# Hand-synchronised five-engine kernel for the GroupNorm/resampling-conv, causal-attention and expert-choice FFN block, with one PSUM slot for each drain engine

A Trainium2 kernel in raw Bass, reviewed for correctness before it was run.

## The reference

~~~python
import numpy as np
import jax
import jax.numpy as jnp
def _softmax(x, axis=-1):
    return jax.nn.softmax(x, axis=axis)
def _gelu(x):
    return jax.nn.gelu(x, approximate=True)
def _silu(x):
    return jax.nn.silu(x)
def _sigmoid(x):
    return jax.nn.sigmoid(x)
def _layernorm(x, axis=-1, eps=1e-05):
    m = jnp.mean(x, axis=axis, keepdims=True)
    v = jnp.var(x, axis=axis, keepdims=True)
    return (x - m) / jnp.sqrt(v + eps)
def _scatter_add(tgt, idx, src, axis=0):
    return tgt.at[idx].add(src)
def _segment_sum(src, seg, n):
    return jax.ops.segment_sum(src, seg, n)
kernel_name = 'mk_conv_attn_hybrid_d2_conv_nhwc128_r4_d35eea'
def setup_inputs(seed: int=0):
    np.random.seed(seed)
    _w = jnp.asarray
    def _rec_inputs():
        import jax
        import jax.numpy as jnp
        _gk = jax.random.key(seed)
        x = 0.0001032 + 1 * jax.random.normal(jax.random.fold_in(_gk, 1), (16, 32, 32, 32), jnp.float32)
        return x
    x = _rec_inputs()
    def _L0_conv_setup():
        import jax, jax.numpy as jnp
        import numpy as np
        IN_SIZE = 32
        OUT_SIZE = 32
        FILTER_SIZE = 6
        UP_FACTOR = 2
        DN_FACTOR = 2
        SLOPE = 0.2
        GAIN = float(np.sqrt(2.0))
        def _firwin_kaiser(numtaps, cutoff, width, fs):
            nyq = 0.5 * fs
            atten = 2.285 * (numtaps - 1) * np.pi * (width / nyq) + 7.95
            if atten > 50:
                beta = 0.1102 * (atten - 8.7)
            elif atten > 21:
                beta = 0.5842 * (atten - 21) ** 0.4 + 0.07886 * (atten - 21)
            else:
                beta = 0.0
            c = cutoff / nyq
            alpha = 0.5 * (numtaps - 1)
            m = np.arange(numtaps) - alpha
            h = c * np.sinc(c * m)
            h *= np.kaiser(numtaps, beta)
            h /= h.sum()
            return h.astype(np.float32)
        def _make_filter(size, factor):
            taps = FILTER_SIZE * factor
            f1d = _firwin_kaiser(taps, size / 2.0001, size, size)
            f2d = np.outer(f1d, f1d)[None, None]
            return jnp.asarray(f2d, dtype=jnp.float32)
        def _conv_same(x, f):
            k = f.shape[-1]
            pl = (k - 1) // 2
            pr = k - 1 - pl
            return jax.lax.conv_general_dilated(x, f, (1, 1), [(pl, pr), (pl, pr)])
        key = jax.random.key(seed)
        x = jax.random.normal(key, (16, 32, IN_SIZE, IN_SIZE), dtype=jnp.float32)
        bias = jnp.zeros((1, 32, 1, 1), dtype=jnp.float32)
        up_filter = _make_filter(IN_SIZE, UP_FACTOR)
        dn_filter = _make_filter(OUT_SIZE, DN_FACTOR)
        return {'x': x, 'bias': bias, 'up_filter': up_filter, 'dn_filter': dn_filter}
    _L0_conv_all = _L0_conv_setup()
    _L0_conv_in = {k: v for k, v in _L0_conv_all.items() if k in ('bias', 'up_filter', 'dn_filter')}
    del _L0_conv_all
    def _L1_attn_setup():
        import jax, jax.numpy as jnp
        import numpy as np
        B, S, D = (4, 1024, 32)
        key = jax.random.key(seed)
        kx, kq, kk, kv = jax.random.split(key, 4)
        x = jax.random.normal(kx, (B, S, D), dtype=jnp.float32)
        Wq = jax.random.normal(kq, (D, D), dtype=jnp.float32) * (1.0 / np.sqrt(D))
        Wk = jax.random.normal(kk, (D, D), dtype=jnp.float32) * (1.0 / np.sqrt(D))
        Wv = jax.random.normal(kv, (D, D), dtype=jnp.float32) * (1.0 / np.sqrt(D))
        return {'x': x, 'Wq': Wq, 'Wk': Wk, 'Wv': Wv}
    _L1_attn_all = _L1_attn_setup()
    _L1_attn_in = {k: v for k, v in _L1_attn_all.items() if k in ('Wq', 'Wk', 'Wv')}
    del _L1_attn_all
    def _L1_ffn_setup():
        import jax, jax.numpy as jnp
        import numpy as np
        B, S, D, E, H, O, K = (128, 512, 32, 16, 128, 32, 8)
        key = jax.random.key(seed)
        k0, k1, k2, k3 = jax.random.split(key, 4)
        x = jax.random.normal(k0, (B, S, D), dtype=jnp.float32)
        gate_w = jax.random.normal(k1, (E, D), dtype=jnp.float32) * (1.0 / np.sqrt(D))
        gate_b = jnp.zeros((E,), dtype=jnp.float32)
        weight1 = jax.random.uniform(k2, (E, D + 1, H), dtype=jnp.float32, minval=-1.0, maxval=1.0) * (1.0 / np.sqrt(D + 1))
        weight2 = jax.random.uniform(k3, (E, H + 1, O), dtype=jnp.float32, minval=-1.0, maxval=1.0) * (1.0 / np.sqrt(H + 1))
        return {'x': x, 'gate_w': gate_w, 'gate_b': gate_b, 'weight1': weight1, 'weight2': weight2}
    _L1_ffn_all = _L1_ffn_setup()
    _L1_ffn_in = {k: v for k, v in _L1_ffn_all.items() if k in ('gate_w', 'gate_b', 'weight1', 'weight2')}
    del _L1_ffn_all
    return {'x': x, 'L0_conv_bias': _L0_conv_in['bias'], 'L0_conv_up_filter': _L0_conv_in['up_filter'], 'L0_conv_dn_filter': _L0_conv_in['dn_filter'], 'L1_attn_Wq': _L1_attn_in['Wq'], 'L1_attn_Wk': _L1_attn_in['Wk'], 'L1_attn_Wv': _L1_attn_in['Wv'], 'L1_ffn_gate_w': _L1_ffn_in['gate_w'], 'L1_ffn_gate_b': _L1_ffn_in['gate_b'], 'L1_ffn_weight1': _L1_ffn_in['weight1'], 'L1_ffn_weight2': _L1_ffn_in['weight2']}
def reference(x, L0_conv_bias, L0_conv_up_filter, L0_conv_dn_filter, L1_attn_Wq, L1_attn_Wk, L1_attn_Wv, L1_ffn_gate_w, L1_ffn_gate_b, L1_ffn_weight1, L1_ffn_weight2):
    import jax
    import jax.numpy as jnp
    def _L0_conv_ref(x, bias, up_filter, dn_filter):
        import jax, jax.numpy as jnp
        import numpy as np
        IN_SIZE = 32
        OUT_SIZE = 32
        FILTER_SIZE = 6
        UP_FACTOR = 2
        DN_FACTOR = 2
        SLOPE = 0.2
        GAIN = float(np.sqrt(2.0))
        def _firwin_kaiser(numtaps, cutoff, width, fs):
            nyq = 0.5 * fs
            atten = 2.285 * (numtaps - 1) * np.pi * (width / nyq) + 7.95
            if atten > 50:
                beta = 0.1102 * (atten - 8.7)
            elif atten > 21:
                beta = 0.5842 * (atten - 21) ** 0.4 + 0.07886 * (atten - 21)
            else:
                beta = 0.0
            c = cutoff / nyq
            alpha = 0.5 * (numtaps - 1)
            m = np.arange(numtaps) - alpha
            h = c * np.sinc(c * m)
            h *= np.kaiser(numtaps, beta)
            h /= h.sum()
            return h.astype(np.float32)
        def _make_filter(size, factor):
            taps = FILTER_SIZE * factor
            f1d = _firwin_kaiser(taps, size / 2.0001, size, size)
            f2d = np.outer(f1d, f1d)[None, None]
            return jnp.asarray(f2d, dtype=jnp.float32)
        def _conv_same(x, f):
            k = f.shape[-1]
            pl = (k - 1) // 2
            pr = k - 1 - pl
            return jax.lax.conv_general_dilated(x, f, (1, 1), [(pl, pr), (pl, pr)])
        B, C, H, W = x.shape
        x = x + bias
        x = x.reshape(B * C, 1, H, W)
        x = jnp.repeat(jnp.repeat(x, UP_FACTOR, axis=2), UP_FACTOR, axis=3)
        x = _conv_same(x, up_filter)
        x = jax.nn.leaky_relu(x, negative_slope=SLOPE) * GAIN
        x = _conv_same(x, dn_filter)
        x = x[:, :, ::DN_FACTOR, ::DN_FACTOR]
        return x.reshape(B, C, OUT_SIZE, OUT_SIZE)
    def _L1_attn_ref(x, Wq, Wk, Wv):
        import jax, jax.numpy as jnp
        import numpy as np
        B, S, D = (4, 1024, 32)
        b, s, d = x.shape
        q = jnp.einsum('bsd,ed->bse', x, Wq)
        k = jnp.einsum('bsd,ed->bse', x, Wk)
        v = jnp.einsum('bsd,ed->bse', x, Wv)
        scores = jnp.einsum('bqd,bkd->bqk', q, k) / jnp.sqrt(jnp.float32(d))
        causal = jnp.tril(jnp.ones((s, s), dtype=bool))
        scores = jnp.where(causal, scores, jnp.float32(-jnp.inf))
        weights = jax.nn.softmax(scores.astype(jnp.float32), axis=-1)
        out = jnp.einsum('bqk,bkd->bqd', weights, v)
        return out
    def _L1_ffn_ref(x, gate_w, gate_b, weight1, weight2):
        import jax, jax.numpy as jnp
        import numpy as np
        B, S, D, E, H, O, K = (128, 512, 32, 16, 128, 32, 8)
        Bn, Sn, Dn = x.shape
        logits = jnp.einsum('bsd,ed->bse', x, gate_w) + gate_b
        probs = jax.nn.softmax(logits, axis=1)
        vals, idx = jax.lax.top_k(probs.transpose(0, 2, 1), K)
        topv = vals.transpose(0, 2, 1)
        topi = idx.transpose(0, 2, 1)
        flat_idx = topi.reshape(Bn, K * E)
        gathered = jnp.take_along_axis(x, flat_idx[:, :, None], axis=1)
        gathered = gathered.reshape(Bn, K, E, Dn)
        pooled = jnp.einsum('bked,bke->bed', gathered, topv)
        ones = jnp.ones((E, Bn, 1), dtype=x.dtype)
        h = jnp.concatenate([pooled.transpose(1, 0, 2), ones], axis=-1)
        h = jax.nn.gelu(jnp.einsum('ebd,edh->ebh', h, weight1), approximate=False)
        h = jnp.concatenate([h, ones], axis=-1)
        out = jnp.einsum('ebh,eho->ebo', h, weight2)
        out = out.transpose(1, 0, 2)
        weighted = jnp.einsum('beo,bke->bkeo', out, topv).reshape(Bn, K * E, O)
        outputs = jnp.zeros((Bn, Sn, O), dtype=x.dtype)
        outputs = outputs.at[jnp.arange(Bn)[:, None], flat_idx].add(weighted)
        return outputs
    def _gn(v, G=32, eps=1e-05):
        B_, H_, W_, C_ = v.shape
        g = v.reshape(B_, H_, W_, G, C_ // G)
        m = jnp.mean(g, axis=(1, 2, 4), keepdims=True)
        s = jnp.var(g, axis=(1, 2, 4), keepdims=True)
        return ((g - m) / jnp.sqrt(s + eps)).reshape(v.shape)
    def _ln_c(v, eps=1e-06):
        m = jnp.mean(v, axis=-1, keepdims=True)
        s = jnp.var(v, axis=-1, keepdims=True)
        return (v - m) / jnp.sqrt(s + eps)
    def _ln_t(v, eps=1e-05):
        m = jnp.mean(v, axis=-1, keepdims=True)
        s = jnp.var(v, axis=-1, keepdims=True)
        return (v - m) / jnp.sqrt(s + eps)
    def _to_tokens(v):
        B_, H_, W_, C_ = v.shape
        return v.reshape(B_, H_ * W_, C_)
    def _from_tokens(t, like):
        return t.reshape(like.shape)
    x = x + _L0_conv_ref(_gn(x), L0_conv_bias, L0_conv_up_filter, L0_conv_dn_filter)
    t = _to_tokens(x)
    t = t + _L1_attn_ref(_ln_t(t), L1_attn_Wq, L1_attn_Wk, L1_attn_Wv)
    t = t + _L1_ffn_ref(_ln_t(t), L1_ffn_gate_w, L1_ffn_gate_b, L1_ffn_weight1, L1_ffn_weight2)
    x = _from_tokens(t, x)
    return x
_drawn_inputs = setup_inputs
def setup_inputs(seed=0):
    import zlib
    import numpy as np
    out = dict(_drawn_inputs(seed))
    spreads = {'L0_conv_bias': (0.0, 0.1), 'L1_ffn_gate_b': (0.0, 0.1)}
    factors = {'L1_ffn_gate_w': 8.0, 'L1_ffn_weight1': 8.0, 'L1_ffn_weight2': 8.0}
    for name, (base, spread) in spreads.items():
        noise = np.random.default_rng([zlib.crc32(name.encode()), seed]).standard_normal(out[name].shape)
        drawn = base * np.exp(spread * noise) if base else spread * noise
        out[name] = jnp.asarray(drawn.astype(out[name].dtype))
    for name, factor in factors.items():
        out[name] = (out[name] * factor).astype(out[name].dtype)
    return out
~~~

## The kernel

A first version; none has passed the check yet.

The kernel runs the whole block for 16 images in four groups of four, in raw Bass with explicit semaphores. The up- and down-sampling filters become Toeplitz matmuls over seven row shifts, with the nonlinearity applied as ScalarE evacuates PSUM and the gain folded into the residual add. Attention works in a 31-dimensional mean-free basis whose spare row carries the softmax shift and the denominators. Routing takes the top eight tokens per expert and pools and scatters by matmul, while a three-stage software pipeline overlaps convolution, attention and routing of neighbouring groups.

~~~python
from contextlib import ExitStack
import numpy as np
import concourse.bass as bass
from concourse import mybir
F32 = mybir.dt.float32
BF16 = mybir.dt.bfloat16
ALU = mybir.AluOpType
ACT = mybir.ActivationFunctionType
X = mybir.AxisListType.X
B, H, W, C = 16, 32, 32, 32
S = H * W
P = 128
GB = P // C
G = B // GB
KT = S // P
TAPS = 12
PAD = (TAPS - 1) // 2
SHIFTS = [0, -1, 1, -2, 2, -3, 3]
NS = len(SHIFTS)
AROWS = 2 * NS + 1
TROW = 128
UP_AT, DN_AT = 58, 57
EW = 2 * W + 1
E_ = 16
HID = 128
GE = GB * E_
TOP = 8
HALF = 256
NEG = -1.0e30
SLOPE, GAIN = 0.2, float(np.sqrt(2.0))
EPS = 1e-5
POFF = [sum((KT - i) * P for i in range(j)) for j in range(KT)]
PCOLS = sum((KT - j) * P for j in range(KT))
SCORE_UNITS = [(i, c, min(HALF, (i + 1) * P - c * HALF)) for i in range(KT) for c in range(i // 2 + 1)]
PROB_UNITS = [(j, c, min(HALF, S - j * P - c * HALF)) for j in range(KT) for c in range((KT - j + 1) // 2)]
NU = len(SCORE_UNITS)
LOGITS_AT = 3
C_ID, C_Q, C_QREP, C_MASK, C_BD, C_BDE, C_SUM, C_COLS = 0, 128, 256, 384, 512, 516, 520, 524
def constants():
    q = np.zeros((C, C), np.float64)
    for i in range(C - 1):
        q[:i + 1, i] = 1.0 / np.sqrt((i + 1.0) * (i + 2.0))
        q[i + 1, i] = -(i + 1.0) / np.sqrt((i + 1.0) * (i + 2.0))
    t = np.zeros((P, C_COLS), np.float32)
    t[:, C_ID:C_ID + P] = np.eye(P)
    t[:, C_Q:C_Q + P] = np.kron(np.eye(GB), q)
    t[:C, C_QREP:C_QREP + P] = np.tile(q, (1, GB))
    t[:, C_MASK:C_MASK + P] = np.triu(np.full((P, P), NEG), 1)
    t[:, C_BD:C_BD + GB] = np.kron(np.eye(GB), np.ones((C, 1)))
    t[:GE, C_BDE:C_BDE + GB] = np.kron(np.eye(GB), np.ones((E_, 1)))
    t[C - 1::C, C_SUM:C_SUM + GB] = np.eye(GB)
    return t
def order():
    a = [("xT", g, 0) for g in range(G)] + [("small", 0, i) for i in range(3)] + [("dnT", 0, 0)]
    b = []
    for t in range(-1, G + 1):
        att, conv, route = 0 <= t < G, t + 1 < G, 0 <= t - 1
        if route:
            a += [("proj", t - 1, 0), ("proj", t - 1, 1)]
        if att:
            a += [("score", t, v) for v in range(NU)]
        if route:
            a += [("uT", t - 1, 0)]
        if att:
            a += [("shift", t, 0)]
        if conv:
            a += [("down", t + 1, 0)]
            b += [("up", t + 1, i) for i in range(4)]
        if route:
            a += [("wT", t - 1, 0), ("pool", t - 1, 0)]
        if conv:
            a += [("centred", t + 1, 0), ("zT", t + 1, 0)]
        if att:
            b += [("prob", t, v) for v in range(LOGITS_AT)]
        if route:
            b += [("logits", t - 1, 0)]
        if att:
            b += [("prob", t, v) for v in range(LOGITS_AT, NU)] + [("pv", t, 0), ("pv", t, 1)]
        if conv:
            b += [("tok", t + 1, 0), ("yT", t + 1, 0), ("yT", t + 1, 1)]
    a += [("o2", 0, 0), ("o2T", 0, 0)] + [("scatter", g, 0) for g in range(G)]
    b += [("hid", 0, 0)]
    return {u: n for n, u in enumerate(a)}, {u: n for n, u in enumerate(b)}
def hybrid_kernel(nc, x, bias, up_filter, dn_filter, Wq, Wk, Wv, gate_w, gate_b, weight1, weight2, out):
    x_tokens = x.rearrange("b h w c -> b (h w) c").rearrange("(g b) (p k) c -> g p b k c", g=G, k=KT)
    out_tokens = out.rearrange("b h w c -> b (h w) c").rearrange("(g b) (p k) c -> g p b k c", g=G, k=KT)
    cst_dram = nc.inline_tensor(constants(), name="shape_constants").ap()
    tables = nc.dram_tensor("filter_tables", (2, AROWS, TROW), F32, kind="Internal").ap()
    with ExitStack() as ctx:
        def sb(name, shape, dt=F32):
            return ctx.enter_context(nc.sbuf_tensor(name, shape, dt))
        def sem(name):
            return ctx.enter_context(nc.semaphore(name))
        cst = sb("cst", [P, C_COLS])
        ident = cst[:, C_ID:C_ID + P]
        ident16 = sb("ident16", [P, P], BF16)
        mask16 = sb("mask16", [P, P], BF16)
        x_all = sb("x_all", [P, G, GB * KT * C])
        xT_all = sb("xT_all", [P, G, S])
        xin = sb("xin", [P, S])
        biasr = sb("biasr", [P, H])
        stats = sb("stats", [P, G, 2, 6])
        mv = sb("mv", [P, G, 2])
        grstd = sb("grstd", [P, G])
        pads = sb("pads", [32, 2, TROW])
        dnrow = sb("dnrow", [32, TAPS])
        U = sb("U", [P, NS, 2, 2 * W])
        D = sb("D", [P, NS, C])
        y = sb("y", [P, GB, S])
        yflat = y[:, :, :].rearrange("p b s -> p (b s)")
        upE = yflat[:, 0:AROWS * EW].rearrange("p (a t) -> p a t", a=AROWS)
        upD = yflat[:, 1024:1024 + AROWS * 2 * W].rearrange("p (a t) -> p a t", a=AROWS)
        dnE = yflat[0:C, 2048:2048 + AROWS * 2 * W].rearrange("p (a t) -> p a t", a=AROWS)
        w1_sb = yflat[0:C + 1, 0:E_ * HID].rearrange("p (e h) -> p e h", e=E_)
        w2_sb = yflat[:, 2048:2048 + E_ * C].rearrange("p (e c) -> p e c", e=E_)
        w2b_sb = yflat[0:1, 3072:3072 + E_ * C].rearrange("p (e c) -> p e c", e=E_)
        tT = sb("tT", [P, S])
        z = sb("z", [P, KT, P])
        zT = sb("zT", [P, S])
        yT = sb("yT", [P, S])
        prob = sb("prob", [P, GB, PCOLS])
        x_by_tile = prob[:, 0, 0:G * S].rearrange("p (g k d) -> p g k d", g=G, k=KT)
        sq = sb("sq", [P, S])
        zss = sb("zss", [P, 32])
        uss = sb("uss", [P, 32])
        zrstd = sb("zrstd", [P, 32])
        urstd = sb("urstd", [P, 32])
        mpart = sb("mpart", [P, 2, GB, 4])
        negmax = sb("negmax", [P, KT, GB, C])
        oT = sb("oT", [P, S])
        t2_all = sb("t2_all", [P, G, S])
        rsum = sb("rsum", [P, KT, GB])
        nmean = sb("nmean", [P, 32])
        u = sb("u", [P, KT, P])
        uT = sb("uT", [P, S])
        att = uT[:, :].rearrange("p (k d) -> p k d", k=KT)
        lg = sb("lg", [GE, S])
        probs = sb("probs", [GE, S])
        rest = sb("rest", [GE, S])
        top8 = sb("top8", [GE, TOP])
        ntop = sb("ntop", [GE, 1])
        esum = sb("esum", [GE, 1])
        wT = sb("wT", [P, KT, GE])
        pooled = sb("pooled", [C + 1, E_, B])
        wq_sb = sb("wq_sb", [C, C])
        wk_sb = sb("wk_sb", [C, C])
        wv_sb = sb("wv_sb", [C, C])
        gw_sb = sb("gw_sb", [E_, GB, C])
        gb_sb = sb("gb_sb", [GE, 1])
        wvT = sb("wvT", [C, C])
        A_sb = sb("A_sb", [C, C])
        T1 = sb("T1", [C, GB, C])
        gateT = sb("gateT", [P, GB, E_])
        Vbd = sb("Vbd", [P, P + GB])
        Bbd = sb("Bbd", [P, GB, C])
        ones = sb("ones", [1, B])
        power = sb("power", [P, 1])
        hid = sb("hid", [HID, E_, B])
        o2 = sb("o2", [C, B, E_])
        obd = sb("obd", [GE, G, GB, C])
        psA = ctx.enter_context(nc.psum_tensor("psA", [P, 4, 512], F32))
        psB = ctx.enter_context(nc.psum_tensor("psB", [P, 4, 512], F32))
        A, Bu = order()
        def slotA(*unit):
            return psA[:, :, 0:HALF]
        def slotB(*unit):
            return psB[:, :, 0:HALF]
        x_loaded = [sem(f"x_loaded{g}") for g in range(G)]
        cst_loaded = sem("cst_loaded")
        proj_loaded = sem("proj_loaded")
        ffn_loaded = sem("ffn_loaded")
        filters_loaded = sem("filters_loaded")
        tables_stored = sem("tables_stored")
        toeplitz_loaded = sem("toeplitz_loaded")
        pads_zero = sem("pads_zero")
        fills_ready = sem("fills_ready")
        masks_ready = sem("masks_ready")
        a_filled, a_drained = sem("a_filled"), sem("a_drained")
        b_filled, b_drained = sem("b_filled"), sem("b_drained")
        up_ready = sem("up_ready")
        dn_reversed = sem("dn_reversed")
        xn_ready = sem("xn_ready")
        x_sorted = sem("x_sorted")
        xin_ready = sem("xin_ready")
        z_squared = sem("z_squared")
        power_ready = sem("power_ready")
        max_ready = sem("max_ready")
        causal = sem("causal")
        t2_mean = sem("t2_mean")
        t2_centred = sem("t2_centred")
        t2_squared = sem("t2_squared")
        t2_var = sem("t2_var")
        t2_rstd = sem("t2_rstd")
        z_var, z_rstd = sem("z_var"), sem("z_rstd")
        g_var, g_rstd = sem("g_var"), sem("g_rstd")
        u_ready = sem("u_ready")
        lg_max = sem("lg_max")
        lg_exp = sem("lg_exp")
        route_ready = sem("route_ready")
        obd_ready = sem("obd_ready")
        result = sem("result")
        stored = sem("stored")
        dve_chain = sem("dve_chain")
        block = ctx.enter_context(nc.Block())
        @block.sync
        def _(sp):
            sp.dma_start(cst[:, :], cst_dram).then_inc(cst_loaded, 16)
            for g in range(G):
                sp.dma_start(x_all[:, g, :].rearrange("p (b k c) -> p b k c", b=GB, k=KT),
                             x_tokens[g]).then_inc(x_loaded[g], 16)
            sp.dma_start(wq_sb[:, :], Wq).then_inc(proj_loaded, 16)
            sp.dma_start(wk_sb[:, :], Wk).then_inc(proj_loaded, 16)
            sp.dma_start(wv_sb[:, :], Wv).then_inc(proj_loaded, 16)
            for b in range(GB):
                sp.dma_start(gw_sb[:, b, :], gate_w).then_inc(proj_loaded, 16)
                sp.dma_start(gb_sb[E_ * b:E_ * b + E_, :], gate_b.rearrange("(e a) -> e a", a=1)).then_inc(proj_loaded, 16)
            sp.wait_ge(a_filled, A["down", G - 1, 0] + 1)
            sp.dma_start(w1_sb[:, :, :], weight1.rearrange("e d h -> d e h")).then_inc(ffn_loaded, 16)
            sp.dma_start(w2_sb[:, :, :], weight2[:, 0:HID, :].rearrange("e h o -> h e o")).then_inc(ffn_loaded, 16)
            sp.dma_start(w2b_sb[:, :, :], weight2[:, HID:HID + 1, :].rearrange("e h o -> h e o")).then_inc(ffn_loaded, 16)
            for g in range(G):
                sp.wait_ge(result, g + 1)
                sp.dma_start(out_tokens[g], x_all[:, g, :].rearrange("p (b k c) -> p b k c", b=GB, k=KT)).then_inc(stored, 16)
            sp.wait_ge(stored, 16 * G)
        @block.gpsimd
        def _(pool):
            nc.gpsimd.memset(pads[:, :, :], 0.0).then_inc(pads_zero, 1)
            nc.gpsimd.memset(dnrow[:, :], 0.0).then_inc(pads_zero, 1)
            nc.gpsimd.memset(z[:, :, :], 1.0).then_inc(fills_ready, 1)
            nc.gpsimd.memset(negmax[:, :, :, :], 0.0).then_inc(fills_ready, 1)
            nc.gpsimd.memset(pooled[:, :, :], 1.0).then_inc(fills_ready, 1)
            nc.gpsimd.memset(ones[:, :], 1.0).then_inc(fills_ready, 1)
            nc.gpsimd.memset(power[:, :], -0.5).then_inc(power_ready, 1)
            pool.wait_ge(power_ready, 1)
            def inverse_root(v, n):
                return nc.gpsimd.tensor_tensor(v, v, power[:, 0:1].broadcast_to([P, n]), ALU.pow)
            def conv_input(g):
                pool.wait_ge(xn_ready, g + 1)
                if g == 0:
                    pool.wait_ge(filters_loaded, 48)
                else:
                    pool.wait_ge(b_filled, Bu["up", g - 1, 3] + 1)
                nc.gpsimd.tensor_tensor(xin[:, :].rearrange("p (h w) -> p h w", h=H),
                                        x_all[:, g, :].rearrange("p (h w) -> p h w", h=H),
                                        biasr[:, :].unsqueeze(2).broadcast_to([P, H, W]), ALU.add).then_inc(xin_ready, 1)
            def causal_blocks(g):
                for v, (j, c, N) in enumerate(PROB_UNITS):
                    if c == 0:
                        pool.wait_ge(b_drained, Bu["prob", g, v] + 1)
                        blk = prob[:, :, POFF[j]:POFF[j] + P]
                        nc.gpsimd.affine_select(out=blk, in_=blk, compare_op=ALU.is_ge, fill=0.0, base=0,
                                                pattern=[[0, GB], [1, P]], channel_multiplier=-1).then_inc(causal, 1)
            def centre(g):
                v = u[:, :, :].rearrange("p k (b c) -> p (k b) c", c=C)
                pool.wait_ge(t2_mean, g + 1)
                if g >= 1:
                    pool.wait_ge(a_filled, A["pool", g - 1, 0] + 1)
                nc.gpsimd.tensor_tensor(v, t2_all[:, g, :].rearrange("p (n c) -> p n c", c=C),
                                        nmean[:, :].unsqueeze(2).broadcast_to([P, 32, C]), ALU.add).then_inc(t2_centred, 1)
                pool.wait_ge(t2_var, g + 1)
                inverse_root(urstd[:, :], 32).then_inc(t2_rstd, 1)
                pool.wait_ge(t2_rstd, g + 1)
                nc.gpsimd.tensor_tensor(v, v, urstd[:, :].unsqueeze(2).broadcast_to([P, 32, C]), ALU.mult).then_inc(u_ready, 1)
            for g in range(G):
                pool.wait_ge(g_var, g + 1)
                inverse_root(grstd[:, g:g + 1], 1).then_inc(g_rstd, 1)
                if g == 0:
                    conv_input(0)
            for t in range(-1, G + 1):
                if t >= 1:
                    centre(t - 1)
                if t + 2 < G:
                    conv_input(t + 2)
                if 0 <= t < G:
                    causal_blocks(t)
                if t + 1 < G:
                    pool.wait_ge(z_var, t + 2)
                    inverse_root(zrstd[:, :], 32).then_inc(z_rstd, 1)
        @block.scalar
        def _(act):
            act.dma_start(biasr[:, :], bias.rearrange("a h c d -> a (h c d)").broadcast_to([P, H])).then_inc(filters_loaded, 16)
            act.wait_ge(pads_zero, 2)
            act.dma_start(pads[2:2 + TAPS, 0, UP_AT:UP_AT + TAPS], up_filter[0, 0]).then_inc(filters_loaded, 16)
            act.dma_start(dnrow[2:2 + TAPS, :], dn_filter[0, 0]).then_inc(filters_loaded, 16)
            act.wait_ge(filters_loaded, 48)
            act.wait_ge(dn_reversed, 1)
            act.dma_start(tables.rearrange("f a t -> a f t"), pads[0:AROWS, :, :]).then_inc(tables_stored, 16)
            act.wait_ge(tables_stored, 16)
            up_src = bass.AP(tensor=tables.tensor, offset=0, ap=[[2, C], [TROW, AROWS], [1, EW]])
            dn_src = bass.AP(tensor=tables.tensor, offset=AROWS * TROW, ap=[[2, C], [TROW, AROWS], [1, 2 * W]])
            for b in range(GB):
                act.dma_start(upE[C * b:C * b + C, :, :], up_src).then_inc(toeplitz_loaded, 16)
            act.dma_start(dnE[:, :, :], dn_src).then_inc(toeplitz_loaded, 16)
            for g in range(G):
                act.wait_ge(x_loaded[g], 16)
                nc.scalar.activation(x_by_tile[:, g].rearrange("p k (b c) -> p b k c", b=GB),
                                     x_all[:, g, :].rearrange("p (b k c) -> p b k c", b=GB, k=KT), ACT.Copy).then_inc(x_sorted, 1)
            def leaky(g, i):
                act.wait_ge(b_filled, Bu["up", g, i] + 1)
                if i == 0 and g >= 1:
                    act.wait_ge(a_filled, A["down", g - 1, 0] + 1)
                nc.scalar.activation(y[:, :, HALF * i:HALF * i + HALF], slotB("up", g, i), ACT.Relu,
                                     ).then_inc(b_drained, 1)
            def exps(g, v):
                j, c, N = PROB_UNITS[v]
                o = POFF[j] + c * HALF
                act.wait_ge(b_filled, Bu["prob", g, v] + 1)
                nc.scalar.activation(prob[:, :, o:o + N], slotB("prob", g, v)[:, :, 0:N], ACT.Exp).then_inc(b_drained, 1)
            def logits(g):
                act.wait_ge(b_filled, Bu["logits", g, 0] + 1)
                act.wait_ge(proj_loaded, 16 * 11)
                nc.scalar.activation(lg[:, :].rearrange("p (a n) -> p a n", a=4), slotB("logits", g, 0)[0:GE],
                                     ACT.Identity, bias=gb_sb[:, 0:1]).then_inc(b_drained, 1)
            def exp_logits(g):
                act.wait_ge(lg_max, g + 1)
                nc.scalar.activation(probs[:, :], lg[:, :], ACT.Exp, bias=ntop[:, 0:1],
                                     accum_out=esum[:, 0:1]).then_inc(lg_exp, 1)
            def halves(dst, name, g, i):
                act.wait_ge(b_filled, Bu[name, g, i] + 1)
                nc.scalar.activation(dst[:, 512 * i:512 * i + 512].rearrange("p (a n) -> p a n", a=2),
                                     slotB(name, g, i)[:, 2 * i:2 * i + 2], ACT.Copy).then_inc(b_drained, 1)
            for t in range(-1, G + 1):
                if t - 1 >= 0:
                    act.wait_ge(t2_centred, t)
                    nc.scalar.activation(sq[:, :], u[:, :, :].rearrange("p k d -> p (k d)"), ACT.Square).then_inc(t2_squared, 1)
                if t + 1 < G:
                    for i in range(4):
                        leaky(t + 1, i)
                if 0 <= t < G:
                    for v in range(NU):
                        if v == LOGITS_AT and t >= 1:
                            logits(t - 1)
                        if v == LOGITS_AT + 6 and t >= 1:
                            exp_logits(t - 1)
                        exps(t, v)
                    for i in range(2):
                        halves(oT, "pv", t, i)
                elif t == G:
                    logits(t - 1)
                    exp_logits(t - 1)
                if t + 1 < G:
                    act.wait_ge(a_filled, A["centred", t + 1, 0] + 1)
                    if t >= 1:
                        act.wait_ge(t2_rstd, t)
                    nc.scalar.activation(sq[:, :].rearrange("p (a n) -> p a n", a=4), slotA("centred", t + 1, 0),
                                         ACT.Square).then_inc(z_squared, 1)
                    act.wait_ge(b_filled, Bu["tok", t + 1, 0] + 1)
                    nc.scalar.activation(t2_all[:, t + 1, :].rearrange("p (a n) -> p a n", a=4), slotB("tok", t + 1, 0),
                                         ACT.Copy).then_inc(b_drained, 1)
                    for i in range(2):
                        halves(yT, "yT", t + 1, i)
            act.wait_ge(b_filled, Bu["hid", 0, 0] + 1)
            nc.scalar.activation(hid[:, :, :], slotB("hid", 0, 0)[:, 0, :].rearrange("p (e b) -> p e b", e=E_),
                                 ACT.Gelu).then_inc(b_drained, 1)
        @block.vector
        def _(dve):
            chained = [0]
            def link(ins):
                chained[0] += 1
                ins.then_inc(dve_chain, 1)
                dve.wait_ge(dve_chain, chained[0])
            def filled(*unit):
                dve.wait_ge(a_filled, A[unit] + 1)
                return slotA(*unit)
            def group_norm(g):
                src = filled("xT", g, 0).rearrange("p a (e q) -> p a e q", e=2)
                dst = xT_all[:, g, :].rearrange("p (q a e) -> p a e q", a=4, e=2)
                nc.vector.tensor_copy(dst, src).then_inc(a_drained, 1)
                dve.wait_ge(a_drained, A["xT", g, 0] + 1)
                for i in range(2):
                    link(nc.vector.bn_stats(stats[:, g, i, :], xT_all[:, g, 512 * i:512 * i + 512]))
                link(nc.vector.bn_aggr(mv[:, g, :], stats[:, g, :, :].rearrange("p a s -> p (a s)")))
                nc.vector.tensor_scalar(grstd[:, g:g + 1], mv[:, g, 1:2], EPS, None, ALU.add).then_inc(g_var, 1)
                dve.wait_ge(g_rstd, g + 1)
                nc.vector.tensor_scalar(x_all[:, g, :], xT_all[:, g, :], mv[:, g, 0:1], grstd[:, g:g + 1],
                                        ALU.subtract, ALU.mult).then_inc(xn_ready, 1)
            dve.wait_ge(filters_loaded, 48)
            nc.vector.tensor_copy(pads[:, 1, DN_AT:DN_AT + TAPS], dnrow[:, ::-1]).then_inc(dn_reversed, 1)
            dve.wait_ge(cst_loaded, 16)
            nc.vector.tensor_copy(ident16[:, :], ident).then_inc(masks_ready, 1)
            nc.vector.tensor_copy(mask16[:, :], cst[:, C_MASK:C_MASK + P]).then_inc(masks_ready, 1)
            for g in range(G):
                group_norm(g)
            s = filled("small", 0, 0)
            link(nc.vector.tensor_copy(wvT[:, :], s[0:C, 0, 0:C]))
            link(nc.vector.tensor_copy(A_sb[:, :], s[0:C, 1, 0:C]))
            nc.vector.tensor_tensor(gateT[:, :, :], s[:, 2, 0:E_].unsqueeze(1).broadcast_to([P, GB, E_]),
                                    cst[:, C_BD:C_BD + GB].unsqueeze(2).broadcast_to([P, GB, E_]), ALU.mult).then_inc(a_drained, 1)
            s = filled("small", 0, 1)
            link(nc.vector.tensor_copy(T1[:, :, :], s[0:C, 0, 0:C].unsqueeze(1).broadcast_to([C, GB, C])))
            link(nc.vector.tensor_copy(Vbd[:, P:P + GB], cst[:, C_SUM:C_SUM + GB]))
            nc.vector.tensor_tensor(Vbd[:, 0:P].rearrange("p (b c) -> p b c", b=GB), s[:, 1, 0:C].unsqueeze(1).broadcast_to([P, GB, C]),
                                    cst[:, C_BD:C_BD + GB].unsqueeze(2).broadcast_to([P, GB, C]), ALU.mult).then_inc(a_drained, 1)
            s = filled("small", 0, 2)
            link(nc.vector.tensor_scalar(Bbd[:, :, :], s[:, 0, 0:C].unsqueeze(1).broadcast_to([P, GB, C]),
                                         float(C) ** -0.5, None, ALU.mult))
            nc.vector.tensor_tensor(Bbd[:, :, :], Bbd[:, :, :],
                                    cst[:, C_BD:C_BD + GB].unsqueeze(2).broadcast_to([P, GB, C]), ALU.mult).then_inc(a_drained, 1)
            dve.wait_ge(toeplitz_loaded, 16 * 5)
            link(nc.vector.tensor_tensor(upD[:, :, :], upE[:, :, 0:2 * W], upE[:, :, 1:2 * W + 1], ALU.add))
            nc.vector.tensor_tensor(U[:, :, 0, :], upD[:, 1:2 * NS:2, :], upD[:, 2:2 * NS + 1:2, :], ALU.add).then_inc(up_ready, 1)
            nc.vector.tensor_tensor(U[:, :, 1, :], upD[:, 0:2 * NS - 1:2, :], upD[:, 1:2 * NS:2, :], ALU.add).then_inc(up_ready, 1)
            s = filled("dnT", 0, 0)
            nc.vector.tensor_copy(D[:, :, :], s[:, 0, 0:NS * C].rearrange("p (m c) -> p m c", m=NS)).then_inc(a_drained, 1)
            dve.wait_ge(fills_ready, 4)
            def attention_out(g):
                for p in range(2):
                    s = filled("proj", g, p)
                    link(nc.vector.reciprocal(rsum[:, 4 * p:4 * p + 4, :], s[:, :, P:P + GB]))
                    nc.vector.tensor_tensor(att[:, 4 * p:4 * p + 4, :].rearrange("p k (b c) -> p k b c", b=GB),
                                            s[:, :, 0:P].rearrange("p k (b c) -> p k b c", b=GB),
                                            rsum[:, 4 * p:4 * p + 4, :].unsqueeze(3).broadcast_to([P, 4, GB, C]),
                                            ALU.mult).then_inc(a_drained, 1)
                dve.wait_ge(a_drained, A["proj", g, 1] + 1)
                dve.wait_ge(b_drained, Bu["tok", g, 0] + 1)
                link(nc.vector.tensor_tensor(t2_all[:, g, :], t2_all[:, g, :], att[:, :, :].rearrange("p k d -> p (k d)"), ALU.add))
                link(nc.vector.tensor_reduce(nmean[:, :], t2_all[:, g, :].rearrange("p (n c) -> p n c", c=C), X, ALU.add))
                nc.vector.tensor_scalar(nmean[:, :], nmean[:, :], -1.0 / C, None, ALU.mult).then_inc(t2_mean, 1)
            def deviation(g):
                dve.wait_ge(t2_squared, g + 1)
                link(nc.vector.tensor_reduce(uss[:, :], sq[:, :].rearrange("p (n c) -> p n c", c=C), X, ALU.add))
                nc.vector.tensor_scalar(urstd[:, :], uss[:, :], 1.0 / C, EPS, ALU.mult, ALU.add).then_inc(t2_var, 1)
            def score_max(g, v):
                i, c, N = SCORE_UNITS[v]
                s = filled("score", g, v)[:, :, 0:N]
                last = c == i // 2
                if last and c == 0:
                    nc.vector.tensor_reduce(negmax[:, i, :, C - 1], s, X, ALU.max, negate=True).then_inc(a_drained, 1)
                    return
                nc.vector.tensor_reduce(mpart[:, i % 2, :, c], s, X, ALU.max).then_inc(a_drained, 1)
                if last:
                    dve.wait_ge(a_drained, A["score", g, v] + 1)
                    ins = nc.vector.tensor_reduce(negmax[:, i, :, C - 1], mpart[:, i % 2, :, 0:c + 1], X, ALU.max, negate=True)
                    if i == KT - 1:
                        ins.then_inc(max_ready, 1)
            def route_max(g):
                dve.wait_ge(b_drained, Bu["logits", g, 0] + 1)
                link(nc.vector.max(top8[:, :], lg[:, :]))
                nc.vector.tensor_scalar(ntop[:, :], top8[:, 0:1], -1.0, None, ALU.mult).then_inc(lg_max, 1)
            def route(g):
                dve.wait_ge(lg_exp, g + 1)
                link(nc.vector.reciprocal(esum[:, :], esum[:, :]))
                link(nc.vector.tensor_scalar(probs[:, :], probs[:, :], esum[:, 0:1], None, ALU.mult))
                link(nc.vector.max(top8[:, :], probs[:, :]))
                link(nc.vector.match_replace(rest[:, :], top8[:, :], probs[:, :], 0.0))
                nc.vector.tensor_tensor(xT_all[0:GE, g, :], probs[:, :], rest[:, :], ALU.subtract).then_inc(route_ready, 1)
            for t in range(-1, G + 1):
                att_on, conv_on, route_on = 0 <= t < G, t + 1 < G, t >= 1
                if route_on:
                    attention_out(t - 1)
                if att_on:
                    for v in range(NU):
                        if v == 4 and route_on:
                            deviation(t - 1)
                        score_max(t, v)
                elif route_on:
                    deviation(t - 1)
                if route_on:
                    src = filled("uT", t - 1, 0).rearrange("p a (e q) -> p a e q", e=2)
                    nc.vector.tensor_copy(uT[:, :].rearrange("p (q a e) -> p a e q", a=4, e=2), src).then_inc(a_drained, 1)
                if att_on:
                    s = filled("shift", t, 0)
                    v4 = yT[:, :].rearrange("p (a n) -> p a n", a=4)
                    nc.vector.tensor_tensor(v4, v4, s, ALU.add).then_inc(a_drained, 1)
                if route_on:
                    route_max(t - 1)
                if conv_on:
                    s = filled("down", t + 1, 0)
                    nc.vector.scalar_tensor_tensor(out=tT[:, :].rearrange("p (a n) -> p a n", a=4), in0=s, scalar=GAIN,
                                                   in1=xT_all[:, t + 1, :].rearrange("p (a n) -> p a n", a=4),
                                                   op0=ALU.mult, op1=ALU.add).then_inc(a_drained, 1)
                if route_on:
                    g = t - 1
                    route(g)
                    s = filled("wT", g, 0)
                    nc.vector.tensor_copy(wT[:, :, :].rearrange("p (a e) n -> p a e n", e=2),
                                          s[:, :, 0:2 * GE].rearrange("p a (e n) -> p a e n", e=2)).then_inc(a_drained, 1)
                    s = filled("pool", g, 0)
                    for b in range(GB):
                        ins = nc.vector.tensor_copy(pooled[0:C, :, GB * g + b], s[C * b:C * b + C, 0, E_ * b:E_ * b + E_])
                    ins.then_inc(a_drained, 1)
                if conv_on:
                    g = t + 1
                    s = filled("centred", g, 0).rearrange("p a (n c) -> p a n c", c=C)
                    dve.wait_ge(z_squared, g + 1)
                    link(nc.vector.tensor_reduce(zss[:, :], sq[:, :].rearrange("p (n c) -> p n c", c=C), X, ALU.add))
                    nc.vector.tensor_scalar(zrstd[:, :], zss[:, :], 1.0 / C, EPS, ALU.mult, ALU.add).then_inc(z_var, 1)
                    dve.wait_ge(z_rstd, g + 1)
                    nc.vector.tensor_tensor(z[:, :, :].rearrange("p (a k) (b c) -> p a (k b) c", a=4, c=C)[:, :, :, 0:C - 1],
                                            s[:, :, :, 0:C - 1],
                                            zrstd[:, :].rearrange("p (a n) -> p a n", a=4).unsqueeze(3).broadcast_to([P, 4, 8, C - 1]),
                                            ALU.mult).then_inc(a_drained, 1)
                    s = filled("zT", g, 0)
                    nc.vector.tensor_copy(zT[:, :].rearrange("p (a n) -> p a n", a=4), s).then_inc(a_drained, 1)
            s = filled("o2", 0, 0)
            nc.vector.tensor_copy(o2[:, :, :], s[0:C, 0, :].rearrange("p (b e) -> p b e", b=B)).then_inc(a_drained, 1)
            s = filled("o2T", 0, 0)
            for g in range(G):
                ins = nc.vector.tensor_tensor(obd[:, g, :, :], s[0:GE, g, 0:C].unsqueeze(1).broadcast_to([GE, GB, C]),
                                              cst[0:GE, C_BDE:C_BDE + GB].unsqueeze(2).broadcast_to([GE, GB, C]), ALU.mult)
            ins.then_inc(a_drained, 1)
            for g in range(G):
                s = filled("scatter", g, 0).rearrange("p a (e b c) -> p a e b c", e=2, b=GB)
                t2v = t2_all[:, g, :].rearrange("p (a e b c) -> p a e b c", a=4, e=2, b=GB)
                ov = x_all[:, g, :].rearrange("p (b a e c) -> p a e b c", b=GB, a=4, e=2)
                for e in range(2):
                    ins = nc.vector.tensor_tensor(ov[:, :, e], s[:, :, e], t2v[:, :, e], ALU.add)
                    if e == 0:
                        continue
                    ins.then_inc(result, 1)
        @block.tensor
        def _(pe):
            def slot_a(*unit):
                if A[unit] >= 1:
                    pe.wait_ge(a_drained, A[unit])
                return slotA(*unit)
            def slot_b(*unit):
                if Bu[unit] >= 1:
                    pe.wait_ge(b_drained, Bu[unit])
                return slotB(*unit)
            def turn(s, src):
                for k in range(KT):
                    ins = nc.tensor.transpose(s[:, k // 2, k % 2 * P:k % 2 * P + P], src(k), ident)
                return ins
            pe.wait_ge(cst_loaded, 16)
            for g in range(G):
                pe.wait_ge(x_sorted, g + 1)
                turn(slot_a("xT", g, 0), lambda k: x_by_tile[:, g, k, :]).then_inc(a_filled, 1)
            pe.wait_ge(proj_loaded, 16 * 11)
            s = slot_a("small", 0, 0)
            nc.tensor.matmul(s[0:C, 0, 0:C], wv_sb[:, :], ident[0:C, 0:C], start=True, stop=True)
            nc.tensor.matmul(s[0:C, 1, 0:C], wq_sb[:, :], wk_sb[:, :], start=True, stop=True)
            nc.tensor.matmul(s[:, 2, 0:E_], gw_sb[:, :, :], ident[0:E_, 0:E_], start=True, stop=True).then_inc(a_filled, 1)
            s = slot_a("small", 0, 1)
            pe.wait_ge(a_drained, A["small", 0, 0] + 1)
            nc.tensor.matmul(s[0:C, 0, 0:C], A_sb[:, :], cst[0:C, C_Q:C_Q + C], start=True, stop=True)
            nc.tensor.matmul(s[:, 1, 0:C], cst[0:C, C_QREP:C_QREP + P], wvT[:, :], start=True, stop=True).then_inc(a_filled, 1)
            s = slot_a("small", 0, 2)
            pe.wait_ge(a_drained, A["small", 0, 1] + 1)
            nc.tensor.matmul(s[:, 0, 0:C], T1[:, :, :], cst[0:C, C_Q:C_Q + C], start=True, stop=True).then_inc(a_filled, 1)
            pe.wait_ge(toeplitz_loaded, 16 * 5)
            s = slot_a("dnT", 0, 0)
            dn_flat = dnE.rearrange("p a t -> p (a t)")
            for m in range(NS):
                ins = nc.tensor.matmul(s[:, 0, C * m:C * m + C], dn_flat[:, 2 * W * (2 * m + 1):2 * W * (2 * m + 3)], ident[0:C, 0:C], start=True, stop=True)
            ins.then_inc(a_filled, 1)
            pe.wait_ge(masks_ready, 2)
            pe.wait_ge(fills_ready, 4)
            pe.wait_ge(up_ready, 2)
            def part(v, m):
                return v[:, :, max(0, m):W + min(0, m)]
            def up_pieces(g):
                for i in range(4):
                    for n, m in enumerate(SHIFTS):
                        if n == 0:
                            s = slot_b("up", g, i)
                            if i == 0:
                                pe.wait_ge(xin_ready, g + 1)
                        for b in range(GB):
                            xv = xin[C * b:C * b + C, HALF * i:HALF * i + HALF].rearrange("p (h w) -> p h w", w=W)
                            ins = nc.tensor.matmul(part(s[:, b].rearrange("p (h w) -> p h w", w=W), -m),
                                                   U[C * b:C * b + C, m + 3, :, :], part(xv, m),
                                                   start=n == 0, stop=n == NS - 1)
                        if n == NS - 1:
                            ins.then_inc(b_filled, 1)
                        yield
            def down_pieces(g):
                s = slot_a("down", g, 0)
                pe.wait_ge(b_drained, Bu["up", g, 3] + 1)
                if g == 0:
                    pe.wait_ge(a_drained, A["dnT", 0, 0] + 1)
                for i in range(4):
                    for n, m in enumerate(SHIFTS):
                        for b in range(GB):
                            yv = y[:, b, HALF * i:HALF * i + HALF].rearrange("p (h w) -> p h w", w=W)
                            ov = s[C * b:C * b + C, i].rearrange("p (h w) -> p h w", w=W)
                            ins = nc.tensor.matmul(part(ov, -m), D[:, m + 3, :], part(yv, m),
                                                   start=n == 0, stop=n == NS - 1)
                        if i == 3 and n == NS - 1:
                            ins.then_inc(a_filled, 1)
                        yield
            def score(g, v):
                i, c, N = SCORE_UNITS[v]
                s = slot_a("score", g, v)
                diagonal = c == i // 2
                if v == 0:
                    pe.wait_ge(a_drained, A["zT", g, 0] + 1)
                    pe.wait_ge(b_drained, Bu["yT", g, 1] + 1)
                for b in range(GB):
                    r = slice(C * b, C * b + C)
                    ins = nc.tensor.matmul(s[:, b, 0:N], yT[r, P * i:P * i + P], zT[r, c * HALF:c * HALF + N],
                                           start=True, stop=not diagonal)
                if diagonal:
                    for b in range(GB):
                        ins = nc.tensor.matmul(s[:, b, N - P:N], ident16[:, :], mask16[:, :], start=False, stop=True)
                ins.then_inc(a_filled, 1)
            def prob_scores(g, v):
                j, c, N = PROB_UNITS[v]
                s = slot_b("prob", g, v)
                q = P * j + HALF * c
                if v == 0:
                    pe.wait_ge(a_drained, A["shift", g, 0] + 1)
                for b in range(GB):
                    r = slice(C * b, C * b + C)
                    ins = nc.tensor.matmul(s[:, b, 0:N], zT[r, P * j:P * j + P], yT[r, q:q + N], start=True, stop=True)
                ins.then_inc(b_filled, 1)
            def weighted(g):
                for i in range(2):
                    s = slot_b("pv", g, i)
                    if i == 0:
                        pe.wait_ge(b_drained, Bu["prob", g, NU - 1] + 1)
                        pe.wait_ge(causal, KT * (g + 1))
                    for a in (2 * i, 2 * i + 1):
                        for j in range(2 * a + 2):
                            lo = max(P * j, HALF * a)
                            for b in range(GB):
                                o = POFF[j] + lo - P * j
                                N = HALF * a + HALF - lo
                                ins = nc.tensor.matmul(s[C * b:C * b + C, a, HALF - N:HALF], z[:, j, C * b:C * b + C],
                                                       prob[:, b, o:o + N], start=j == 0, stop=j == 2 * a + 1)
                    ins.then_inc(b_filled, 1)
            def project(g):
                for p in range(2):
                    s = slot_a("proj", g, p)
                    pe.wait_ge(b_drained, Bu["pv", g, 1] + 1)
                    ov = oT[:, :].rearrange("p (q k) -> p k q", k=KT)
                    for k in range(4):
                        ins = nc.tensor.matmul(s[:, k, 0:P + GB], ov[:, 4 * p + k, :], Vbd[:, :], start=True, stop=True)
                    ins.then_inc(a_filled, 1)
            def logits(g):
                s = slot_b("logits", g, 0)
                pe.wait_ge(a_drained, A["uT", g, 0] + 1)
                for a in range(4):
                    ins = nc.tensor.matmul(s[0:GE, a], gateT[:, :, :], uT[:, HALF * a:HALF * a + HALF], start=True, stop=True)
                ins.then_inc(b_filled, 1)
            def pool_tokens(g):
                s = slot_a("wT", g, 0)
                pe.wait_ge(route_ready, g + 1)
                wv = xT_all[0:GE, g, :].rearrange("p (q k) -> p k q", k=KT)
                for k in range(KT):
                    ins = nc.tensor.transpose(s[:, k // 2, k % 2 * GE:k % 2 * GE + GE], wv[:, k, :], ident[0:GE, 0:GE])
                ins.then_inc(a_filled, 1)
                s = slot_a("pool", g, 0)
                pe.wait_ge(a_drained, A["wT", g, 0] + 1)
                for k in range(KT):
                    ins = nc.tensor.matmul(s[:, 0, 0:GE], u[:, k, :], wT[:, k, :], start=k == 0, stop=k == KT - 1)
                ins.then_inc(a_filled, 1)
            def tokens(g):
                s = slot_a("centred", g, 0)
                pe.wait_ge(a_drained, A["down", g, 0] + 1)
                for k in range(KT):
                    ins = nc.tensor.matmul(s[:, k // 2, k % 2 * P:k % 2 * P + P], tT[:, P * k:P * k + P],
                                           cst[:, C_Q:C_Q + P], start=True, stop=True)
                ins.then_inc(a_filled, 1)
                tv = tT[:, :].rearrange("p (q k) -> p k q", k=KT)
                turn(slot_b("tok", g, 0), lambda k: tv[:, k, :]).then_inc(b_filled, 1)
                s = slot_a("zT", g, 0)
                pe.wait_ge(a_drained, A["centred", g, 0] + 1)
                turn(s, lambda k: z[:, k, :]).then_inc(a_filled, 1)
                for i in range(2):
                    s = slot_b("yT", g, i)
                    pe.wait_ge(a_drained, A["zT", g, 0] + 1)
                    for a in (2 * i, 2 * i + 1):
                        ins = nc.tensor.matmul(s[:, a], Bbd[:, :, :], zT[:, HALF * a:HALF * a + HALF], start=True, stop=True)
                    ins.then_inc(b_filled, 1)
            def take(pieces, n):
                for _ in range(n):
                    next(pieces, None)
            for t in range(-1, G + 1):
                att_on, conv_on, route_on = 0 <= t < G, t + 1 < G, t >= 1
                if route_on:
                    project(t - 1)
                up = up_pieces(t + 1) if conv_on else iter(())
                take(up, 6 if att_on else 4 * NS)
                if att_on:
                    for v in range(NU):
                        score(t, v)
                        take(up, 1 + (v % 8 == 7))
                take(up, 4 * NS)
                if route_on:
                    pe.wait_ge(u_ready, t)
                    turn(slot_a("uT", t - 1, 0), lambda k: u[:, k, :]).then_inc(a_filled, 1)
                if att_on:
                    s = slot_a("shift", t, 0)
                    pe.wait_ge(max_ready, t + 1)
                    turn(s, lambda k: negmax[:, k, :, :]).then_inc(a_filled, 1)
                down = down_pieces(t + 1) if conv_on else iter(())
                if att_on:
                    for v in range(NU):
                        if v == LOGITS_AT and route_on:
                            logits(t - 1)
                        prob_scores(t, v)
                        take(down, 1 + (v % 2))
                elif route_on:
                    logits(t - 1)
                take(down, 4 * NS)
                if route_on:
                    pool_tokens(t - 1)
                if att_on:
                    weighted(t)
                if conv_on:
                    tokens(t + 1)
            pe.wait_ge(ffn_loaded, 48)
            s = slot_b("hid", 0, 0)
            pe.wait_ge(a_drained, A["pool", G - 1, 0] + 1)
            for e in range(E_):
                ins = nc.tensor.matmul(s[:, 0, B * e:B * e + B], w1_sb[:, e, :], pooled[:, e, :], start=True, stop=True)
            ins.then_inc(b_filled, 1)
            s = slot_a("o2", 0, 0)
            pe.wait_ge(b_drained, Bu["hid", 0, 0] + 1)
            sv = s[0:C, 0, :].rearrange("p (b e) -> p e b", b=B)
            for e in range(E_):
                nc.tensor.matmul(sv[:, e, :], w2_sb[:, e, :], hid[:, e, :], start=True, stop=False)
                ins = nc.tensor.matmul(sv[:, e, :], w2b_sb[:, e, :], ones[:, :], start=False, stop=True)
            ins.then_inc(a_filled, 1)
            s = slot_a("o2T", 0, 0)
            pe.wait_ge(a_drained, A["o2", 0, 0] + 1)
            for g in range(G):
                ins = nc.tensor.transpose(s[0:GE, g, 0:C], o2[:, GB * g:GB * g + GB, :], ident[0:C, 0:C])
            ins.then_inc(a_filled, 1)
            for g in range(G):
                s = slot_a("scatter", g, 0) if g < 1 else slotA("scatter", g, 0)
                if g >= 1:
                    pe.wait_ge(result, g)
                pe.wait_ge(a_drained, A["o2T", 0, 0] + 1)
                wv = xT_all[0:GE, g, :].rearrange("p (q k) -> p k q", k=KT)
                for k in range(KT):
                    ins = nc.tensor.matmul(s[:, k // 2, k % 2 * P:k % 2 * P + P], wv[:, k, :], obd[:, g, :, :], start=True, stop=True)
                ins.then_inc(a_filled, 1)
_INS = ['x', 'L0_conv_bias', 'L0_conv_up_filter', 'L0_conv_dn_filter', 'L1_attn_Wq', 'L1_attn_Wk', 'L1_attn_Wv',
        'L1_ffn_gate_w', 'L1_ffn_gate_b', 'L1_ffn_weight1', 'L1_ffn_weight2']
_OUTS = [((16, 32, 32, 32), 'float32')]
def kernel(**inputs):
    import numpy as _np
    import concourse.bacc as _bacc
    from concourse import mybir as _mybir
    from concourse.bass_utils import run_bass_kernel_spmd as _run
    nc = _bacc.Bacc("TRN2", target_bir_lowering=False, num_devices=1)
    arrays, args = {}, []
    for name in _INS:
        a = _np.ascontiguousarray(inputs[name])
        arrays[f"in_{name}_dram"] = a
        args.append(nc.dram_tensor(f"in_{name}_dram", a.shape, _mybir.dt.from_np(a.dtype), kind="ExternalInput").ap())
    for i, (shape, dtype) in enumerate(_OUTS):
        dt = _mybir.dt.from_np(_np.dtype(dtype))
        args.append(nc.dram_tensor(f"out_{i}_dram", shape, dt, kind="ExternalOutput").ap())
    hybrid_kernel(nc, *args)
    r = _run(nc, [arrays], core_ids=[0])
    return r.results[0]["out_0_dram"]
~~~

## The check

The check is the build for the chip, then a run in the instruction-level simulator with its race detector on. The run must end, and the outputs must be finite and agree with the reference within bounds. The ways it can end:

A. it passes
B. a data race: two accesses to the same memory (SBUF, PSUM or DRAM) that nothing orders, a PSUM bank conflict among them
C. a semaphore race: a wait that different increments can meet, or an increment or clear that is not ordered with a wait and can change what the wait sees
D. deadlock or hang: instructions wait on each other for ever, whether the build finds the cycle, the simulator stops, or the run times out
E. NaN or inf turns up in an output or on the way
F. wrong values: finite, but they differ from the reference by more than the check allows
G. a read of memory that was never written or still holds another tile's data, or an access out of bounds
H. the build refuses the kernel: no space, an operand or instruction that the hardware rules do not allow, or a check of the builder such as low-precision accumulation
I. the chip stops the program with an error

## The review, before the run

**Slots and order.** `order()` was compared with the PE, ACT and DVE programs for t = -1..4. The A sequence is proj, score, uT, shift, down, wT, pool, centred, zT. The B sequence is up, prob 0-2, logits, prob 3-19, pv, tok, yT. All three engines keep these orders. Both unit lists have 20 entries, equal to `NU`. `slotA` and `slotB` always return the same half of four banks. PE waits for `a_drained >= A[unit]` or `b_drained >= Bu[unit]`, so every earlier unit has been drained first. ACT also reads psA for `centred`, but DVE waits for `z_squared` before it drains that unit. The scatter units are paced by `pe.wait_ge(result, g)`. No bank conflict was found.

**Counts.** The DMA totals match their waits:
- `proj_loaded`: 3 + 8 = 11 DMAs.
- `filters_loaded`: 48.
- `toeplitz_loaded`: 80.
- `ffn_loaded`: 48.

`causal` gains 8 per group, against `KT * (g + 1)`. Every shared DMA semaphore is awaited only at its full total.

**Deadlock.** The tight chain is at t=1. ACT waits for `t2_centred`, which needs Pool's `centre(0)`, then `t2_mean`, then proj(0,1). PE issues proj before it needs leaky(2,0), so the chain opens. `exp_logits` waits for `lg_max`, which needs only logits that are already drained. No cycle was found.

**Reuse.**
- `sq`: the z square waits for `t2_rstd`; the t2 square follows `t2_mean`, which DVE issues after its linked `zss` reduction.
- `y`: the Toeplitz tables are consumed before `up_ready` and dnT. The FFN weights load after down(3).
- `att` over `uT`: a new proj is filled only after the previous logits matmul.
- `x_by_tile` inside `prob`: read by the xT transposes long before the first exps.
- `u`, `xin`, `oT`, `zT` and `yT` each have an ordering wait. Dependent reads on DVE are linked or separated by a semaphore round trip.

**Accumulation and initialisation.** Down and pv use separate quadrants, and their first matmul covers the full width. The mask matmul adds only onto columns already written. The unwritten lane of `z`, row 32 of `pooled`, and `negmax` are filled by memset. No read of unwritten PSUM was found.

**Space.** The SBUF tensors sum to about 212,200 bytes per partition. The Trainium skill's "SBUF — State Buffer" gives about 208 KiB usable (212,992 bytes). It is tight, but it appears to fit with small alignment padding.

**Algebra.** The reference unpacks the NHWC array as NCHW, so h is the channel and w, c are the filtered axes. The shifts and the Toeplitz matrices follow that. Up taps at `2c - t' + 5` and down taps at `t' - 2c + 5` agree with left padding 5. The Helmert basis, causal direction, denominators, top-8 mask and token permutation also check.

**Least trusted place: `leaky`.** The reference computes `jax.nn.leaky_relu(x, negative_slope=SLOPE) * GAIN` with slope 0.2. The kernel evacuates with:

`nc.scalar.activation(y[:, :, HALF * i:HALF * i + HALF], slotB("up", g, i), ACT.Relu, )`

This is max(x, 0). `SLOPE` is defined but never used. No second path restores the negative side: `down` reads only `y`, and `scalar=GAIN` supplies only √2.

An up-sampled value of -1 should contribute -0.283 before the down filter, and here it contributes 0. With roughly unit-variance normalised input, half the samples are negative. The missing term averages about 0.2 × 1.414 × 0.4 ≈ 0.11 and varies from element to element.

That error enters the residual, then both layer norms. It can also change which tokens the 8×-scaled gate selects, which moves whole FFN contributions to other tokens. Everything stays finite, so the run should end and fail the comparison.

Smaller doubts are the SBUF margin, `ALU.pow` on GpSimd and the reversed access pattern `dnrow[:, ::-1]`.

Chances: A 1%, B 4%, C 1%, D 2%, E 1%, F 85%, G 1%, H 4%, I 1%.

Forecast: F

## The result

The version gave wrong values.

~~~text
output 0 (16, 32, 32, 32): relative error 1.258e-01 (under 2e-2 is asked for); farthest at (5, 24, 24, 8): -34.090538024902344 for -21.13602066040039
~~~

## The repair

A later version passed the same check. Against the failing version:

~~~diff
--- before.py
+++ after.py
@@ -183,6 +183,7 @@
         x_sorted = sem("x_sorted")
         xin_ready = sem("xin_ready")
         z_squared = sem("z_squared")
+        y_ready = sem("y_ready")
         power_ready = sem("power_ready")
         max_ready = sem("max_ready")
         causal = sem("causal")
@@ -295,12 +296,11 @@
                 act.wait_ge(x_loaded[g], 16)
                 nc.scalar.activation(x_by_tile[:, g].rearrange("p k (b c) -> p b k c", b=GB),
                                      x_all[:, g, :].rearrange("p (b k c) -> p b k c", b=GB, k=KT), ACT.Copy).then_inc(x_sorted, 1)
-            def leaky(g, i):
+            def keep(g, i):
                 act.wait_ge(b_filled, Bu["up", g, i] + 1)
                 if i == 0 and g >= 1:
                     act.wait_ge(a_filled, A["down", g - 1, 0] + 1)
-                nc.scalar.activation(y[:, :, HALF * i:HALF * i + HALF], slotB("up", g, i), ACT.Relu,
-                                     ).then_inc(b_drained, 1)
+                nc.scalar.activation(y[:, :, HALF * i:HALF * i + HALF], slotB("up", g, i), ACT.Copy).then_inc(b_drained, 1)
             def exps(g, v):
                 j, c, N = PROB_UNITS[v]
                 o = POFF[j] + c * HALF
@@ -325,7 +325,7 @@
                     nc.scalar.activation(sq[:, :], u[:, :, :].rearrange("p k d -> p (k d)"), ACT.Square).then_inc(t2_squared, 1)
                 if t + 1 < G:
                     for i in range(4):
-                        leaky(t + 1, i)
+                        keep(t + 1, i)
                 if 0 <= t < G:
                     for v in range(NU):
                         if v == LOGITS_AT and t >= 1:
@@ -433,6 +433,10 @@
                     ins = nc.vector.tensor_reduce(negmax[:, i, :, C - 1], mpart[:, i % 2, :, 0:c + 1], X, ALU.max, negate=True)
                     if i == KT - 1:
                         ins.then_inc(max_ready, 1)
+            def leaky(g, i):
+                v = y[:, :, HALF * i:HALF * i + HALF]
+                dve.wait_ge(b_drained, Bu["up", g, i] + 1)
+                nc.vector.scalar_tensor_tensor(out=v, in0=v, scalar=SLOPE, in1=v, op0=ALU.mult, op1=ALU.max).then_inc(y_ready, 1)
             def route_max(g):
                 dve.wait_ge(b_drained, Bu["logits", g, 0] + 1)
                 link(nc.vector.max(top8[:, :], lg[:, :]))
@@ -448,13 +452,20 @@
                 att_on, conv_on, route_on = 0 <= t < G, t + 1 < G, t >= 1
                 if route_on:
                     attention_out(t - 1)
+                leaks = iter(range(4 if conv_on else 0))
                 if att_on:
                     for v in range(NU):
                         if v == 4 and route_on:
                             deviation(t - 1)
                         score_max(t, v)
+                        if (6 + v + 1 + (v + 1) // 8) // NS > (6 + v + v // 8) // NS:
+                            for i in leaks:
+                                leaky(t + 1, i)
+                                break
                 elif route_on:
                     deviation(t - 1)
+                for i in leaks:
+                    leaky(t + 1, i)
                 if route_on:
                     src = filled("uT", t - 1, 0).rearrange("p a (e q) -> p a e q", e=2)
                     nc.vector.tensor_copy(uT[:, :].rearrange("p (q a e) -> p a e q", a=4, e=2), src).then_inc(a_drained, 1)
@@ -566,7 +577,7 @@
                         yield
             def down_pieces(g):
                 s = slot_a("down", g, 0)
-                pe.wait_ge(b_drained, Bu["up", g, 3] + 1)
+                pe.wait_ge(y_ready, 4 * (g + 1))
                 if g == 0:
                     pe.wait_ge(a_drained, A["dnT", 0, 0] + 1)
                 for i in range(4):
~~~

## Which parts matter

Each of these was run through the same check:

- only the part of the repair at lines 186 to 186 (from `power_ready = sem("power_ready")`) of the failing version: gave wrong values, as before
- only the part of the repair at lines 451 to 451 (from `if att_on:`) of the failing version: gave wrong values, as before
- the repair without its part at lines 456 to 569 (from `elif route_on:`) of the failing version: gave wrong values ("output 0 (16, 32, 32, 32): relative error 4.120e-01 (under 2e-2 is asked for); farthest at (10, 9, 21, 2): 34.749961853027344 for 10.819351196289062")

## Why

The fault is in `leaky`, the ScalarE step that moves the up-sampled image from PSUM to `y`:

`nc.scalar.activation(y[:, :, HALF * i:HALF * i + HALF], slotB("up", g, i), ACT.Relu,`

This computes max(v, 0). The reference computes `jax.nn.leaky_relu(x, negative_slope=SLOPE) * GAIN`. For v ≥ 0 the two agree, because `scalar=GAIN` supplies √2 after the linear down filter. For v < 0 the reference passes 0.2·√2·v = 0.283·v into that filter, while the kernel passes 0. `SLOPE` is assigned and never read. `down_pieces` takes its input only from `y`, so nothing later restores the negative side.

No ordering goes wrong. The error enters the residual stream through `tT`, then passes both layer norms, the attention and the FFN. Every value stays finite, so the run ended and the comparison reported a relative error of 1.258e-01 against 2e-2. The farthest element, -34.09 for -21.14, is off by about 13. That is far more than the conv term itself can add, so later stages must have enlarged it. The gate and both FFN weights are scaled by 8. Whether a changed top-8 choice or plain amplification made that particular element is not settled.

The repair splits the step in two:
- ScalarE evacuates with `ACT.Copy`, so the sign survives in `y`.
- DVE then runs in place `op0=ALU.mult, op1=ALU.max` with `scalar=SLOPE`. That is max(0.2·v, v), which is v for v ≥ 0 and 0.2·v for v < 0.

This is the reference's function, so the repair cures the fault rather than quieting the check.

The second writer of `y` needs ordering:
- DVE waits for `b_drained` of the same up unit before it rewrites that part.
- Each rewrite increments `y_ready`, four per group.
- PE's down matmuls now wait `pe.wait_ge(y_ready, 4 * (g + 1))` in place of the `b_drained` wait.
- The next group's overwrite of `y` is still held by ScalarE's existing wait on `a_filled` for `down`.

The condition around the in-loop calls follows PE's interleaving of up pieces with scores. It places the four calls after v = 0, 7, 13 and 19, where an up unit of seven pieces has just been issued. The loop after it takes whatever remains, which is all four at t = -1.

The part runs fit this. The semaphore alone and the `leaks` iterator alone left the result as before, since neither touches a value. The repair without lines 456 to 569 lacked both places that call the DVE `leaky` and also the new PE wait. Its activation was therefore the identity, with slope 1 on the negative side, an error of 0.8 in slope against 0.2 for Relu. The error rose to 4.120e-01. So the calls are needed, or the calls together with the wait, because that run does not separate the two.

Several variants were not run. Keeping `ACT.Relu` and adding the calls would give max(0.2·max(v, 0), max(v, 0)), which is Relu again, so the change to `ACT.Copy` is needed by arithmetic. Keeping the old `b_drained` wait with the calls would let PE read `y` while DVE rewrites it. Renaming the ScalarE helper to `keep` changes no result. Making all four calls after the score loop instead of between scores was not run.

## On a chip

The fault would do the same harm on a chip: ACTIVATE applies the function it is given, so `ACT.Relu` drops the negative side there too and the output is wrong with no error raised. This rests on the code and on the ScalarE skill page's formula `out = func(scale * in + bias)`; no chip run is shown.

## The review in hindsight

The review named the cause and chose the right letter. The deciding step was to set the reference line `leaky_relu(x, negative_slope=SLOPE) * GAIN` beside the activation in `leaky` and to note that "`SLOPE` is defined but never used". It then closed the way out by checking that "`down` reads only `y`, and `scalar=GAIN` supplies only √2", so no second path could hold the 0.2 term.

It also predicted that the error would stay finite, enter both layer norms and possibly change which tokens the 8×-scaled gate selects, which is compatible with a farthest error of about 13 against its conv-level estimate of 0.11. That estimate assumes unit variance after the up filter, where the normalised input is only known before it, so it is rough; the forecast did not depend on it. The doubts it kept small, SBUF space, `ALU.pow` and the reversed pattern, did not stop this version from building and running to the comparison.

## What to carry to other kernels

When a kernel replaces a reference's nonlinearity with an engine function, compare the two on the negative side as well as the positive, and check that every constant of that nonlinearity is read or folded in somewhere in the kernel; an assigned and unused `SLOPE` was visible here before any run. A helper's name proves nothing about the function it passes. When a repair adds a second engine that rewrites a buffer in place, check, among the other orderings of that buffer, that the rewriter waits for the first writer, that the consumer waits for the new last writer with its increments counted for each trip, and that the next overwrite waits for the consumer.
